# A change to a kernel

A Trainium2 kernel in Tile for eight cores. Each change is traced through the code before it is run; then its result is given, and at the end why.

## The inputs

From the reference program:

~~~python
kernel_name = 'mk_vit_tower_d1_tok_img2048_r4_07efa1'
~~~

The reference program's inputs, by name, type and shape, before any split over the cores:

~~~text
x: bfloat16 [16, 192, 64, 2]
L0_tok_log_dt: bfloat16 [192]
L0_tok_B_ri: bfloat16 [192, 64, 2]
L0_tok_inv_A_real: bfloat16 [192, 64]
L0_tok_A_imag: bfloat16 [192, 64]
L0_attn_W_in: bfloat16 [2048, 512]
L0_attn_conv_w: bfloat16 [1024, 1024]
L0_attn_W_x: bfloat16 [160, 1024]
L0_attn_W_dt: bfloat16 [1024, 128]
L0_attn_b_dt: bfloat16 [1024]
L0_attn_D: bfloat16 [1024]
L0_attn_W_out: bfloat16 [512, 1024]
L0_ffn_W_gate: bfloat16 [16, 512]
L0_ffn_W_qkv: bfloat16 [1536, 512]
~~~

## The kernel

This version passes the check below. Parts that the changes do not touch are left out, as marked.

~~~python
import math
import ml_dtypes
import numpy as np
import concourse.bass as bass
import concourse.tile as tile
from concourse import mybir
F32 = mybir.dt.float32
BF = mybir.dt.bfloat16
U32 = mybir.dt.uint32
AF = mybir.ActivationFunctionType
OP = mybir.AluOpType
AX = mybir.AxisListType
NB = 16
NT = 3
HD = 32
MAGIC = 12582912.0
TWO_PI = 6.2831845
BIG = -1.0e30
SCALE = 1.0 / math.sqrt(32.0)
GROUP = [list(range(8))]
K_ID, K_NID, K_COL, K_DEL, K_IOTA, K_OFF, K_SH, K_CO, K_J1, K_END = 0, 128, 256, 260, 292, 308, 436, 632, 824, 848
def input_shard_spec():
    return {
        "L0_attn_conv_w": (("core_a", "core_b", "hbm"), None),
        "L0_attn_D": (("core_a", "core_b", "hbm"),),
        "L0_attn_W_out": (None, ("core_a", "core_b", "hbm")),
    }
def _ramp():
    c = np.zeros((98, 1024), np.float32)
    for g in range(3):
        for j in range(8):
            c[32 * g + j, j * 128:(j + 1) * 128] = np.arange(128)
    c[96, :] = 1.0
    return c.astype(ml_dtypes.bfloat16)
def _constants():
    c = np.zeros((128, K_END), np.float32)
    c[:, K_ID:K_ID + 128] = np.eye(128)
    c[:, K_NID:K_NID + 128] = -np.eye(128)
    c[:64, K_COL] = -1.0
    c[64:, K_COL] = 1.0
    for hj in range(4):
        for hg in range(4):
            for q in range(8):
                c[hj * 32 + hg * 8 + q, K_DEL + hg * 8 + q] = 1.0
    c[:, K_IOTA:K_IOTA + 16] = np.arange(16)
    c[96, K_OFF:K_OFF + 64] = 0.25
    c[97, K_OFF + 64:K_OFF + 128] = 0.25
    for t in range(1, 3):
        o = K_SH + 98 * (t - 1)
        for g in range(3):
            for j in range(8):
                c[32 * g + 8 * t + j, o + 32 * g + j] = 1.0
        c[96, o + 96] = c[97, o + 97] = 1.0
    for g in range(3):
        for j in range(24):
            for s in range(2):
                for m in range(4):
                    c[32 * g + j, K_CO + s * 96 + j * 4 + m] = 128 * m
            c[32 * g + j, K_J1 + j] = 1.0
    c[96, K_CO:K_CO + 96] = 1.0
    c[97, K_CO + 96:K_CO + 192] = 1.0
    return c.astype(ml_dtypes.bfloat16)
def _masks():
    m = np.zeros((128, 388), np.float32)
    for hj in range(4):
        for h in range(2):
            for r in range(32):
                x = 32 * h + r
                m[32 * hj + r, 64 * h:64 * h + x] = BIG
                m[32 * hj + r, 128 + 64 * h + x + 1:192 + 64 * h] = BIG
                m[32 * hj + r, 256 + 64 * h + x] = 1.0
        for g in range(4):
            m[32 * hj + g, 384 + g] = 1.0
    return m.astype(ml_dtypes.bfloat16)
class Op:
    __slots__ = ("eng", "fn", "deps", "banks", "prio", "tab", "left", "end", "start", "who", "lag", "stage", "name", "rank")
class Plan:
    ENGINES = ("pe", "act", "dve", "pool", "sp", "net")
    def __init__(self, nbanks):
        self.ops, self.writer, self.readers, self.nbanks = [], {}, {}, nbanks
        self.level = 0
        self.stage = ""
        self.avail = {}
        self.users = {}
        self.last_of = {}
    def op(self, eng, fn, r="", w="", tab=None, lag=0.0, after=()):
        o = Op()
        o.eng = eng if isinstance(eng, dict) else dict([eng])
        o.fn, o.tab, o.lag, o.stage = fn, tab, lag, self.stage
        o.prio = self.level
        o.left, o.end, o.start, o.who, o.rank = 0, None, 0.0, None, 0.0
        o.name = w
        deps, rs, ws = set(after), r.split(), w.split()
        for k in rs + ws:
            if k in self.writer:
                deps.add(self.writer[k])
        for k in ws:
            deps.update(self.readers.get(k, ()))
        for k in ws:
            self.writer[k] = o
            self.readers[k] = []
        for k in rs:
            if k not in ws:
                self.readers.setdefault(k, []).append(o)
        o.left = max([self.avail.get(k, 0.0) for k in rs + ws] + [0.0])
        o.deps = deps
        o.banks = [k for k in dict.fromkeys(rs + ws) if k[0] == "@"]
        for b in o.banks:
            self.users.setdefault(b, []).append(o)
        self.ops.append(o)
        return o
    @staticmethod
    def hop(a, b):
        if a == b:
            return {"pe": 0.0, "dve": 0.11, "act": 0.06, "pool": 0.03}.get(a, 0.0)
        return 0.2 if a == "pe" or b == "pe" else 0.15
    def ranks(self):
        for o in reversed(self.ops):
            o.rank += min(o.eng.values()) + o.lag
            for d in o.deps:
                d.rank = max(d.rank, o.rank + 0.15)
    def order(self, quota, windows, rounds):
        self.ranks()
        for o in self.ops:
            o.rank -= o.prio
        best, chains = None, {o: o.rank for o in self.ops}
        for window in windows:
            for o in self.ops:
                o.rank = chains[o]
            for n in range(rounds):
                plan = self.forward(quota, window)
                if plan is None:
                    break
                total = max(o.end + o.lag for o in self.ops)
                print("TOTAL", window, n, total)
                if best is None or total < best[0]:
                    best = (total, plan[0], plan[1], [(o, o.who, o.start, o.end) for o in plan[0]])
                self.backward()
        for o, who, start, end in best[3]:
            o.who, o.start, o.end = who, start, end
        return best[1], best[2]
    def backward(self):
        left = {o: 0 for o in self.ops}
        for o in self.ops:
            for d in o.deps:
                left[d] += 1
        at, free = dict.fromkeys(self.ops, 0.0), dict.fromkeys(self.ENGINES, 0.0)
        ready = [o for o in self.ops if not left[o]]
        while ready:
            first = min(max(at[o], free[o.who]) for o in ready)
            o = max((o for o in ready if max(at[o], free[o.who]) <= first + 0.1), key=lambda o: o.end)
            done = max(at[o], free[o.who]) + o.end - o.start
            free[o.who], o.rank = done, done
            ready.remove(o)
            for d in o.deps:
                at[d] = max(at[d], done + d.lag + self.hop(d.who, o.who))
                left[d] -= 1
                if not left[d]:
                    ready.append(d)
    def forward(self, quota, window):
        for o in self.ops:
            o.end = None
        free = dict.fromkeys(self.ENGINES, 0.0)
        table = "exp"
        bank_free = [0.0] * self.nbanks
        owner, pending = {}, {b: len(u) for b, u in self.users.items()}
        live = {}
        rest, out = list(self.ops), []
        while rest:
            ready = []
            for o in rest:
                if any(d.end is None for d in o.deps):
                    continue
                new = [b for b in o.banks if b not in owner]
                if new:
                    idle = sorted(t for t in bank_free if t is not None)
                    if len(idle) < len(new) or live.get(o.stage, 0) + len(new) > quota.get(o.stage, self.nbanks):
                        continue
                best = None
                for who, cost in o.eng.items():
                    start = max(free[who], o.left)
                    for d in o.deps:
                        start = max(start, d.end + d.lag + self.hop(d.who, who))
                    if new:
                        start = max(start, idle[len(new) - 1] + 0.05)
                    extra = 1.3 if who == "act" and o.tab and o.tab != table else 0.0
                    key = start + (0.0 if "SET" in o.name else extra) + 1.3 * (cost - min(o.eng.values()))
                    if best is None or key < best[0]:
                        best = (key, o, who, start + extra, cost, new)
                ready.append(best)
            if not ready:
                return None
            first = min(ready, key=lambda c: c[0])
            _, o, who, start, cost, new = max((c for c in ready if c[2] == first[2] and c[0] <= first[0] + window), key=lambda c: c[1].rank)
            for b in new:
                i = min((t, n) for n, t in enumerate(bank_free) if t is not None)[1]
                owner[b], bank_free[i] = i, None
                live[o.stage] = live.get(o.stage, 0) + 1
            o.start, o.end, o.who = start, start + cost, who
            free[who] = o.end
            if who == "act" and o.tab:
                table = o.tab
            for b in o.banks:
                pending[b] -= 1
                if not pending[b]:
                    bank_free[owner[b]] = max(u.end for u in self.users[b]) + 0.2
                    live[self.users[b][0].stage] -= 1
            rest.remove(o)
            out.append(o)
        return out, owner
def c_act(n):
    return 0.055 + n * 0.000833
def c_dve(n, x=1):
    return 0.065 + n * 0.00105 / x
def c_pe(count, n):
    return count * max(n / 1950.0 + 0.001, 0.03)
def kernel(tc, ins, outs):
    nc = tc.nc
    out = outs[0]
    pe, act, dve, pool, sp = nc.tensor, nc.scalar, nc.vector, nc.gpsimd, nc.sync
    ET = mybir.EngineType
    SYNC = mybir.DependencyInfo(mybir.DependencyClass.Sync, mybir.DependencyReason.DATA)
    wz_done = []
    cst_d = nc.inline_tensor(_constants(), name="cst_tab")
    rmp_d = nc.inline_tensor(_ramp(), name="rmp_tab")
    msk_d = nc.inline_tensor(_masks(), name="msk_tab")
    pid = sp.partition_id()
    gid = pool.partition_id()
    P1, G1 = bass.ds(pid, 1), bass.ds(gid, 1)
    with (
        tc.sbuf_pool(name="w", bufs=1) as wp,
        tc.psum_pool(name="ps", bufs=1) as psp,
    ):
        def sb(shape, dt, name, tag=None):
            return wp.tile(shape, dt, name=name, tag=tag) if tag else wp.tile(shape, dt, name=name)
        wzT = sb([128, 8, 4, 128], BF, "wzT")
        wcT = sb([128, 8, 4, 128], BF, "wcT")
        woT = sb([128, 8, 512], BF, "woT")
        wkv = sb([128, 8, 4, 2, 64], BF, "wkv")
        wq = sb([128, 8, 4, 64], BF, "wq")
        xr = [sb([128, 512], BF, f"xr{t}") for t in range(NT)]
        hr = [sb([128, 512], BF, f"hr{t}") for t in range(NT)]
        ev = [sb([128, 8, 512], BF, f"ev{t}") for t in range(NT - 1)]
        evh = [sb([128, 8, 256], BF, f"evh{h}") for h in range(2)]
        shared = [wzT[:], wcT[:], woT[:], wkv[:], wq[:]] + [x[:] for x in xr + hr + ev + evh]
        pl = sb([24, 1], BF, "pl")
        pm = sb([24, 64], BF, "pm")
        pa = sb([24, 64], BF, "pa")
        pbi = sb([24, 64, 2], BF, "pbi")
        cst = sb([128, K_END], BF, "cst")
        lph = sb([98, 128], BF, "lph")
        lmg = sb([56, 128], BF, "lmg")
        convN = sb([128, 1024], BF, "convN", tag="slot3")
        win = sb([128, 8, 512], BF, "win", tag="slot1")
        dbc = sb([128, 128], BF, "dbc")
        wzN = sb([128, 512], BF, "wzN")
        woN = sb([128, 4, 128], BF, "woN")
        wqN = sb([128, 512], BF, "wqN")
        wvN = sb([64, 512], BF, "wvN")
        wgN = sb([16, 512], BF, "wgN")
        mk = sb([128, 388], BF, "mk")
        rmp = sb([98, 1024], BF, "rmp", tag="slot2")
        lphs = [lph, sb([98, 128], BF, "lph_1"), sb([98, 128], BF, "lph_2")]
        lmgs = [lmg, sb([56, 128], BF, "lmg_1"), sb([56, 128], BF, "lmg_2")]
        xc = [sb([128, 128], BF, f"xc{t}") for t in range(NT)]
        act.dma_start(out=cst[:], in_=cst_d[:, :])
        act.dma_start(out=rmp[:], in_=rmp_d[:, :])
        xv = ins["x"].rearrange("c (t j p) n r -> p t c j (n r)", t=3, j=8)
        def load_x(eng, one, t):
            eng.dma_start(out=xc[t][:], in_=xv[one, t].rearrange("o c j f -> (o c) j f"))
        sp.dma_start(out=pl[:], in_=ins["L0_tok_log_dt"].rearrange("(j p o) -> p j o", p=8, o=1)[P1].rearrange("a j o -> (a j) o"))
        sp.dma_start(out=pm[:], in_=ins["L0_tok_A_imag"].rearrange("(j p) n -> p j n", p=8)[P1].rearrange("a j n -> (a j) n"))
        sp.dma_start(out=pa[:], in_=ins["L0_tok_inv_A_real"].rearrange("(j p) n -> p j n", p=8)[P1].rearrange("a j n -> (a j) n"))
        pool.dma_start(out=pbi[:], in_=ins["L0_tok_B_ri"].rearrange("(j p) n r -> p j n r", p=8)[G1].rearrange("a j n r -> (a j) n r"))
        load_x(sp, P1, 0)
        wrows = ins["L0_attn_W_in"].rearrange("(r p) f -> r p f", p=128)
        sp.dma_start(out=wzN[:], in_=wrows[bass.ds(pid + 8, 1)].rearrange("o p f -> (o p) f"))
        sp.dma_start(out=convN[:], in_=ins["L0_attn_conv_w"][:, :])
        ones = sb([128, 512], BF, "ones")
        dve.memset(ones[:], 1.0)
        nhalf = sb([128, 1], F32, "nhalf")
        dve.memset(nhalf[:], -0.5)
        dve.memset(lph[:], 0.0)
        dve.memset(lmg[:], 0.0)
        winv = ins["L0_attn_W_in"][0:1024, :].rearrange("(a p) f -> p a f", p=128)
        qv = ins["L0_ffn_W_qkv"].rearrange("(s r p) f -> r s p f", s=3, r=8)
        ident = cst[:, K_ID:K_ID + 128]
        delta = cst[:, K_DEL:K_DEL + 32]
        iota = sb([128, 16], F32, "iota")
        plan = Plan(7)
        op = plan.op
        plan.avail.update({
            "cst": 3.0, "pl": 3.4, "pm": 3.8, "pa": 4.0, "pbi": 4.5, "xc0": 4.6, "lph": 1.0, "lmg": 1.0,
            "rmp": 3.6, "wzN": 5.4, "convN": 6.4})
        banks = {}
        def T(k):
            return banks[k]
        def named(name, shape, dt=F32):
            t = sb(shape, dt, name)
            return t
        cc_box = []
        def gather(dst, src, sem, pattern="R p f -> S p R f"):
            return cc_box[0].remote_dma_broadcast_einops(dst, src, remote_sem=cc_box[0].sems[sem], repeat=pattern)
        def send(items, sem, r, w, us, swap=False):
            def fn(e):
                tot = 0
                for dst, src, pat in items:
                    if swap:
                        tot += cc_box[0].remote_dma_broadcast_einops(dst, src, remote_sem=cc_box[0].sems[sem], rearrange=pat, sizes={"b": 2, "j": 8})
                    else:
                        tot += gather(dst, src, sem, pat)
                cc_box[0].wait_inc(cc_box[0].sems[sem], tot, acquire=[a for a, _, _ in items_full])
            items_full = [(d, s, p) for d, s, p in items]
            op(("pool", 0.12 * len(items)), fn, r, w + "_sent order")
            op(("net", us), None, w + "_sent", w, lag=1.0)
        ALL = "R p f -> S p R f"
        def any_(n, x=1):
            return {"act": c_act(n), "dve": c_dve(n, x)}
        def copy(e, dst, src):
            if e is act:
                return act.activation(dst, src, AF.Copy)
            return e.tensor_copy(dst, src)
        plan.stage, plan.level = "tok", 0
        dtv, ea = named("dtv", [24, 1]), named("ea", [24, 64])
        op(("act", 0.1), lambda e: act.activation(dtv[:], pl[:], AF.Exp), "pl", "dtv", tab="exp")
        def load(dst, src, name, kb, after="", eng="act"):
            def fn(e):
                d = e.dma_start(out=dst, in_=src)
                if e is sp:
                    tc.add_manual_dep(d.ins, wz_done[0].ins.name, SYNC, reason="the first exchange goes first")
            op((eng, 0.06 if eng == "act" else 0.4), fn, after, name + "_go")
            op(("net", kb / 340.0), None, name + "_go", name, lag=1.4)
        op(("act", 0.15), lambda e: act.activation(ea[:], pa[:], AF.Exp), "pa", "ea", tab="exp")
        load(win[:, 0:4], winv[:, 0:4], "win0", 512, "ea")
        load(win[:, 4:8], winv[:, 4:8], "win1", 512, "win0_go")
        ti0, ki, ti, lam = named("ti0", [24, 64]), named("ki", [24, 64]), named("ti", [24, 64]), named("lam", [24, 64])
        op(("dve", 0.16), lambda e: dve.tensor_scalar(ti0[:], pm[:], dtv[:], 1.0 / (2.0 * math.pi), OP.mult, OP.mult), "pm dtv", "ti0")
        op(("dve", 0.13), lambda e: dve.tensor_scalar(ki[:], ti0[:], MAGIC, -MAGIC, OP.add, OP.add), "ti0", "ki")
        op(("dve", 0.13), lambda e: dve.tensor_tensor(ti[:], ti0[:], ki[:], OP.subtract), "ti0 ki", "ti")
        op(("pool", 0.1), lambda e: pool.tensor_copy(lph[96:98, :], cst[96:98, K_OFF:K_OFF + 128]), "cst", "lph")
        def pieces(eng, src, dst, n, nm, dn, cp, sub):
            cur, ck = src[:], nm
            e_ = {"dve": dve, "pool": pool}[eng]
            for g in range(n):
                G = slice(32 * g, 32 * g + 24)
                op((eng, cp), lambda e, G=G, cur=cur: e_.tensor_copy(dst[G].rearrange("p (d n) -> p d n", d=2), cur.unsqueeze(1).to_broadcast([24, 2, 64])), ck, f"{dn}{g}")
                if g < n - 1:
                    N = slice(32 * g + 32, 32 * g + 56)
                    r = named(f"{nm}r{g}", [128, 64])
                    op((eng, sub), lambda e, r=r, cur=cur, G=G, N=N: e_.tensor_tensor(r[N], cur, dst[G, 0:64], OP.subtract), f"{ck} {dn}{g}", f"{nm}r{g}")
                    cur, ck = r[N], f"{nm}r{g}"
        pieces("dve", ti, lph, 3, "ti", "lph", 0.17, 0.135)
        op(("pool", 0.2), lambda e: pool.tensor_tensor(lam[:], ea[:], dtv[:].to_broadcast([24, 64]), OP.mult), "ea dtv", "lam")
        pieces("pool", lam, lmg, 2, "lam", "lmg", 0.25, 0.2)
        LPHS = {0: "lph lph0 lph1 lph2", 1: "lph_1", 2: "lph_2"}
        LMGS = {0: "lmg lmg0 lmg1", 1: "lmg_1", 2: "lmg_2"}
        def shift(t):
            def fn(e):
                sh = cst[0:98, K_SH + 98 * (t - 1):K_SH + 98 * t]
                pe.matmul(T(f"@sh{t}")[0:98, 0:128], lhsT=sh, rhs=lph[:], start=True, stop=True)
                pe.matmul(T(f"@sh{t}")[0:56, 128:256], lhsT=sh[0:56, 0:56], rhs=lmg[:], start=True, stop=True)
            op(("pe", 0.15), fn, f"{LPHS[0]} {LMGS[0]} cst me eaT mg00 mg01", f"@sh{t}")
            op({"dve": 0.2, "act": 0.16}, lambda e: copy(e, lphs[t][:], T(f"@sh{t}")[0:98, 0:128]), f"@sh{t}", f"lph_{t}")
            op({"dve": 0.2, "act": 0.16}, lambda e: copy(e, lmgs[t][:], T(f"@sh{t}")[0:56, 128:256]), f"@sh{t}", f"lmg_{t}")
        mg, sn, e2 = {}, {}, {}
        for t in range(NT):
            for hf in range(2):
                mg[t, hf] = sb([128, 512], BF, f"mg{t}{hf}")
                sn[t, hf] = sb([128, 512], BF, f"sn{t}{hf}")
                e2[t, hf] = sb([128, 4, 128], BF, f"e2{t}{hf}")
        nident = cst[:, K_NID:K_NID + 128]
        def phase(t):
            for hf in range(2):
                k = f"{t}{hf}"
                rm = rmp[:, hf * 512:hf * 512 + 512]
                op(("pe", 0.23), lambda e, rm=rm, k=k: pe.matmul(T("@u" + k)[:], lhsT=lphs[t][:], rhs=rm, start=True, stop=True), f"{LPHS[t]} rmp", "@u" + k)
                kk = sb([128, 512], BF, f"kk{k}", tag="kk" + k[1])
                op(("dve", 0.605), lambda e, kk=kk, k=k: dve.tensor_scalar(kk[:], T("@u" + k)[:], MAGIC, -MAGIC, OP.add, OP.add), "@u" + k, "kk" + k[1])
                def fv(e, kk=kk, rm=rm, k=k):
                    pe.matmul(T("@f" + k + "_")[:], lhsT=lphs[t][:], rhs=rm, start=True, stop=False)
                    pe.matmul(T("@f" + k + "_")[:], lhsT=nident, rhs=kk[:], start=False, stop=True)
                op(("pe", 0.45), fv, f"{LPHS[t]} rmp kk{k[1]} cst", "@f" + k + "_")
        def magn(t, after=""):
            for hf in range(2):
                k = f"{t}{hf}"
                op(("pe", 0.23), lambda e, hf=hf, k=k: pe.matmul(T("@m" + k)[:], lhsT=lmgs[t][:], rhs=rmp[0:56, hf * 512:hf * 512 + 512], start=True, stop=True), f"{LMGS[t]} rmp {after}", "@m" + k)
                op(("act", 0.48), lambda e, hf=hf, k=k: act.activation(mg[t, hf][:], T("@m" + k)[:], AF.Exp, scale=-1.0), "@m" + k, "mg" + k, tab="exp")
        def sines(t):
            for hf in range(2):
                k = f"{t}{hf}"
                op(("act", 0.48), lambda e, hf=hf, k=k: act.activation(sn[t, hf][:], T("@f" + k + "_")[:], AF.Sin, scale=TWO_PI), f"@f{k}_ me eaT mg00 mg01", "sn" + k, tab="sin")
        def fine(t, engs):
            for hf in range(2):
                k = f"{t}{hf}"
                op(engs, lambda e, hf=hf: e.tensor_tensor(e2[t, hf][:].rearrange("p j l -> p (j l)"), sn[t, hf][:], mg[t, hf][:], OP.mult), f"sn{k} mg{k}", "e2" + k)
        me, ke, se = named("me", [128, 192]), sb([128, 384], BF, "ke"), named("se", [128, 384])
        CO = cst[0:98, K_CO:K_CO + 192].rearrange("p (s jm) -> p s jm", s=2).unsqueeze(3).to_broadcast([98, 2, 96, 2])
        CM = cst[0:56, K_CO:K_CO + 96].unsqueeze(2).to_broadcast([56, 96, 2])
        def coarse(v, lhs, n, extra):
            k = lhs.shape[0]
            v = v[:, 0:192 * n].rearrange("p (s a e) -> p s a e", s=n, e=2)
            pe.matmul(v, lhsT=lhs, rhs=(CO if n == 2 else CM.unsqueeze(1)), start=True, stop=False)
            j1 = cst[0:k, K_J1:K_J1 + 24].unsqueeze(1).unsqueeze(3).to_broadcast([k, n, 24, 4])
            pe.matmul(v[:, :, :, 1].rearrange("p s (j m) -> p s j m", m=4), lhsT=lhs, rhs=j1, start=False, stop=extra is None)
            if extra is not None:
                pe.matmul(v.rearrange("p s a e -> p (s a e)"), lhsT=nident, rhs=extra, start=False, stop=True)
        op(("pe", 0.1), lambda e: coarse(T("@cm"), lmg[:], 1, None), LMGS[0] + " cst", "@cm")
# ... lines 408 to 413 left out
        def tps(e):
            v = T("@tp")[:, 0:96].rearrange("p (q j) -> p q j", q=4)
            for q, s in enumerate([pa[:], pm[:], pbi[:, :, 0], pbi[:, :, 1]]):
                for h in range(2):
                    pe.matmul(v[64 * h:64 * h + 64, q, :], lhsT=s, rhs=cst[0:24, K_ID:K_ID + 24], start=True, stop=True, tile_position=(0, 64 * h))
# ... lines 419 to 422 left out
        pmT, brT, biT = raw[:, 1, :], raw[:, 2, :], raw[:, 3, :]
        def tt(eng, dst, a, b, o, r, w):
            cost = {"pool": 0.19, "dve": 0.1}[eng]
            op((eng, cost), lambda e: e.tensor_tensor(dst, a, b, o), r, w)
        S = {}
        for n_ in "d1 d2 dd rd t1 t2 t3 t4 rn im rr ris".split():
            S[n_] = named("s_" + n_, [128, 24])
        tt("pool", S["d2"][:], pmT, pmT, OP.mult, "raw", "d2")
        tt("pool", S["t1"][:], biT, pmT, OP.mult, "raw", "t1")
        tt("pool", S["t4"][:], brT, pmT, OP.mult, "raw", "t4")
        tt("pool", S["d1"][:], eaT[:], eaT[:], OP.mult, "eaT", "d1")
        tt("pool", S["dd"][:], S["d1"][:], S["d2"][:], OP.add, "d1 d2", "dd")
        tt("pool", S["t2"][:], brT, eaT[:], OP.mult, "raw eaT", "t2")
        tt("pool", S["t3"][:], biT, eaT[:], OP.mult, "raw eaT", "t3")
        tt("pool", S["rn"][:], S["t1"][:], S["t2"][:], OP.subtract, "t1 t2", "rn")
        tt("pool", S["im"][:], S["t3"][:], S["t4"][:], OP.add, "t3 t4", "im")
        op(("dve", 0.22), lambda e: dve.reciprocal(S["rd"][:], S["dd"][:]), "dd", "rd")
        for k_, src, f_, H in (("rr", "rn", 2.0, 0), ("rr", "im", -2.0, 64), ("ris", "im", 2.0, 0), ("ris", "rn", -2.0, 64)):
            op(("dve", 0.1), lambda e, k_=k_, src=src, f_=f_, H=H: dve.scalar_tensor_tensor(S[k_][H:H + 64], S[src][H:H + 64], f_, S["rd"][H:H + 64], OP.mult, OP.mult), f"{src} rd", f"{k_}{H}")
        plan.stage, plan.level = "w", 0
        def transposed(name, blocks, dst, r, w):
            n = blocks[0].shape[0]
            def fn(e):
                ps = T("@" + name)
                for i, b in enumerate(blocks):
                    pe.transpose(ps[:, i * n:(i + 1) * n], b, cst[0:n, K_ID:K_ID + n])
            op(("pe", 0.4), fn, r + " cst", "@" + name)
            def fc(e):
                r_ = copy(e, dst, T("@" + name)[:, 0:n * len(blocks)])
                if name == "wzt":
                    wz_done.append(r_)
            op(any_(n * len(blocks), 2), fc, "@" + name, w)
        bf_banks = {"@wzt", "@cvt0", "@cvt1", "@wot", "@wkt", "@wqt", "@wgt"}
        wz_my = sb([128, 4, 128], BF, "wz_my")
        transposed("wzt", [wzN[:, k * 128:(k + 1) * 128] for k in range(4)], wz_my[:].rearrange("p k i -> p (k i)"), "wzN", "wz_my")
        send([(wzT[:].rearrange("p r k i -> p r (k i)"), wz_my[:].rearrange("p k i -> p (k i)"), ALL)], 0, "wz_my", "wzT", 2.9)
        convT = sb([128, 8, 128], BF, "convT", tag="pth2")
        for h in range(2):
            transposed(f"cvt{h}", [convN[:, (4 * h + k) * 128:(4 * h + k + 1) * 128] for k in range(4)], convT[:, 4 * h:4 * h + 4].rearrange("p k i -> p (k i)"), "convN", f"convT{h}")
        load(dbc[:], ins["L0_attn_D"][:].partition_broadcast(128), "dbc", 60, "wzT_sent", "sp")
        load(woN[:], ins["L0_attn_W_out"].rearrange("(a p) f -> p a f", p=128), "woN", 250, "wzT_sent", "sp")
        for s in range(2):
            load(wqN[64 * s:64 * s + 64, :], qv[P1, s + 1].rearrange("o p f -> (o p) f"), f"wqN{s}", 64, "woN_go", "sp")
        load(wvN[:], qv[P1, 0].rearrange("o p f -> (o p) f"), "wvN", 64, "woN_go", "sp")
        for t in (1, 2):
            load(xc[t][:], xv[P1, t].rearrange("o c j f -> (o c) j f"), f"xc{t}", 60, "woN_go", "sp")
        load(wgN[:], ins["L0_ffn_W_gate"][:, :], "wgN", 16, "woN_go", "sp")
        load(mk[:], msk_d[:, :], "mk", 83, "woN_go", "sp")
        wo_my = sb([128, 512], BF, "wo_my")
        transposed("wot", [woN[:, a, :] for a in range(4)], wo_my[:], "woN", "wo_my")
        for kh in range(2):
            def fold(e, kh=kh):
                for h in range(4):
                    for k in range(4 * kh, 4 * kh + 4):
                        pe.matmul(T("@wc")[:, h * 128:(h + 1) * 128], lhsT=win[:, k, h * 128:(h + 1) * 128], rhs=convT[:, k, :], start=k == 0 and h == 0, stop=k == 7 and h == 3)
            op(("pe", 1.2), fold, f"win{kh} convT{kh}", "@wc")
        wc_my = sb([128, 4, 128], BF, "wc_my")
        op(("dve", 0.605), lambda e: dve.scalar_tensor_tensor(wc_my[:], T("@wc")[:].rearrange("p (h i) -> p h i", h=4), 0.5, dbc[:].unsqueeze(1).to_broadcast([128, 4, 128]), OP.mult, OP.mult), "@wc dbc", "wc_my")
        send([(wcT[:].rearrange("p r k i -> p r (k i)"), wc_my[:].rearrange("p k i -> p (k i)"), ALL)], 2, "wc_my", "wcT", 2.9)
        send([(woT[:], wo_my[:], ALL)], 1, "wo_my", "woT", 2.9)
        wkv_my = sb([128, 4, 2, 64], BF, "wkv_my")
        transposed("wkt", [wqN[:, k * 128:(k + 1) * 128] for k in range(4)], wkv_my[:].rearrange("p k s i -> p (k s i)"), "wqN0 wqN1", "wkv_my")
        send([(wkv[:].rearrange("p r k s i -> p r (k s i)"), wkv_my[:].rearrange("p k s i -> p (k s i)"), ALL)], 3, "wkv_my", "wkv", 2.9)
        wq_my = sb([128, 4, 64], BF, "wq_my")
        transposed("wqt", [wvN[:, k * 128:(k + 1) * 128] for k in range(4)], wq_my[:].rearrange("p k i -> p (k i)"), "wvN", "wq_my")
        send([(wq[:].rearrange("p r k i -> p r (k i)"), wq_my[:].rearrange("p k i -> p (k i)"), ALL)], 4, "wq_my", "wq", 1.5)
        wgT = sb([128, 4, 16], BF, "wgT")
        transposed("wgt", [wgN[:, k * 128:(k + 1) * 128] for k in range(4)], wgT[:].rearrange("p k i -> p (k i)"), "wgN", "wgT")
        op(("pool", 0.14), lambda e: pool.tensor_copy(iota[:], cst[:, K_IOTA:K_IOTA + 16]), "cst", "iota")
        plan.stage, plan.level = "tok", 0
        tch = named("tch", [128, 1])
# ... lines 494 to 496 left out
        EA, EB = named("EA", [128, 192]), named("EB", [128, 192])
# ... lines 498 to 505 left out
        RR = S["rr"][:].unsqueeze(2).to_broadcast([128, 24, 4])
        RI = S["ris"][:].unsqueeze(2).to_broadcast([128, 24, 4])
        D_A, D_B = DA[:].rearrange("p (j m) -> p j m", m=4), DB[:].rearrange("p (j m) -> p j m", m=4)
# ... lines 509 to 512 left out
        EPQ = {"dve": 0.17, "pool": 0.28}
# ... lines 514 to 517 left out
        def layernorm(bank, nm):
            st, mv, ve, rs = named(nm + "st", [128, 6]), named(nm + "mv", [128, 2]), named(nm + "ve", [128, 1]), named(nm + "rs", [128, 1])
            xn = sb([128, 512], BF, nm + "xn", tag="xnA" if nm[0] == "A" else "xn" + nm)
            xk = "xnA" if nm[0] == "A" else "xn" + nm
            op(("dve", 0.6), lambda e: dve.bn_stats(st[:], T(bank)[:]), bank, nm + "st")
            op(("dve", 0.075), lambda e: dve.bn_aggr(mv[:], st[:]), nm + "st", nm + "mv")
            op(("dve", 0.07), lambda e: dve.tensor_scalar(ve[:], mv[:, 1:2], 1e-5, None, OP.add), nm + "mv", nm + "ve")
            op(("pool", 0.505), lambda e: pool.tensor_tensor(rs[:], ve[:], nhalf[:], OP.pow), nm + "ve", nm + "rs")
            nr = named(nm + "nr", [128, 1])
            if nm != "A0":
                op(("pool", 0.12), lambda e: pool.tensor_scalar(nr[:], mv[:, 0:1], rs[:], -1.0, OP.mult, OP.mult), f"{nm}mv {nm}rs", nm + "nr")
            def norm(e):
                if e is act:
                    act.activation(xn[:], T(bank)[:], AF.Identity, scale=rs[:], bias=nr[:])
                else:
                    dve.tensor_scalar(xn[:], T(bank)[:], mv[:, 0:1], rs[:], OP.subtract, OP.mult)
            if nm == "A0":
                op(("dve", 0.72), norm, f"{bank} {nm}mv {nm}rs", xk)
            else:
                op({"dve": 0.72, "act": 0.665}, norm, f"{bank} {nm}mv {nm}rs {nm}nr", xk)
            return xn, xk
        def flipped(xn, xk, nm):
            xT = named(nm + "T", [128, 4, 128], BF)
            pk = "@" + nm + "p"
            bf_banks.add(pk)
            def tr(e):
                for k in range(4):
                    pe.transpose(T(pk)[:, k * 128:(k + 1) * 128], xn[:, k * 128:(k + 1) * 128], ident)
            op(("pe", c_pe(4, 128)), tr, xk, pk)
            op(any_(512, 2), lambda e: copy(e, xT[:].rearrange("p k t -> p (k t)"), T(pk)[:]), pk, nm + "T")
            return xT
        hT, lnT = {}, {}
        def tok(t):
            xr = xc[t][:].rearrange("p (n r) -> p r n", r=2)
            ak, hk, nk_ = f"@a{t}", f"@hT{t}", f"@h{t}"
            def fa(e):
                for s in range(2):
                    for half in range(2):
                        pe.matmul(T(ak)[64 * half:64 * half + 64, s * 128:(s + 1) * 128], lhsT=xr[:, half ^ s, :], rhs=ident, start=True, stop=True, tile_position=(0, 64 * half))
            op(("pe", 0.3), fa, f"xc{t} cst", ak)
            if t == 0:
                asrc, akey = (lambda: T(ak)), ak
            else:
                a_sb = sb([128, 256], BF, f"a_sb{t}")
                op(("act", 0.27), lambda e: act.activation(a_sb[:], T(ak)[:, 0:256], AF.Copy), ak, f"a_sb{t}")
                asrc, akey = (lambda: a_sb), f"a_sb{t}"
            ms = []
            for s, F_ in ((0, Ptv), (1, Qtv)):
                m = sb([128, 8, 4, NB], BF, f"mm{t}{s}")
                op(("dve", 0.605) if t == 0 else {"dve": 0.605, "pool": 1.2}, lambda e, s=s, F_=F_, m=m: e.tensor_tensor(
                    m[:],
                    asrc()[:, s * 128:(s + 1) * 128].rearrange("p (c j) -> p j c", j=8).unsqueeze(2).to_broadcast([128, 8, 4, NB]),
                    F_[:, 8 * t:8 * t + 8, :].unsqueeze(3).to_broadcast([128, 8, 4, NB]),
                    OP.mult), f"{akey} {'PQ'[s]}t", f"mm{t}{s}")
                ms.append(m)
            def fh(e):
                for j in range(8):
                    for s in range(2):
                        pe.matmul(T(hk)[:, j * 64:(j + 1) * 64], lhsT=e2[t, j // 4][:, j % 4, :], rhs=ms[s][:, j].rearrange("p l c -> p (l c)"), start=s == 0, stop=s == 1)
# ... lines 577 to 580 left out
            def fn(e):
                for l in range(4):
                    pe.matmul(T(nk_)[:, l * 128:(l + 1) * 128], lhsT=h[:, l, :], rhs=ident, start=True, stop=True)
# ... lines 584 to 590 left out
        MOVE = "R (S b j) f -> S (b j R) f"
        def mixer(t):
# ... lines 593 to 597 left out
                def fz(e, hf=hf, zk=zk):
                    for i in range(4):
                        for kk in range(4):
                            pe.matmul(T(zk)[:, i * 128:(i + 1) * 128], lhsT=wzT[:, 4 * hf + i, kk, :], rhs=lnT[t][:, kk, :], start=kk == 0, stop=kk == 3)
                def fx(e, hf=hf, xk=xk):
                    for i in range(4):
                        for kk in range(4):
                            pe.matmul(T(xk)[:, i * 128:(i + 1) * 128], lhsT=wcT[:, 4 * hf + i, kk, :], rhs=lnT[t][:, kk, :], start=kk == 0, stop=kk == 3)
# ... lines 606 to 612 left out
            def fo0(e):
                for l in range(4):
                    pe.matmul(T(ok)[:, l * 128:(l + 1) * 128], lhsT=hT[t][:, l, :], rhs=ident, start=l == 0, stop=False)
                for i in range(4):
                    pe.matmul(T(ok)[:], lhsT=yz[:, i, :], rhs=woT[:, i, :], start=False, stop=False)
            def fo1(e):
                for i in range(4, 8):
                    pe.matmul(T(ok)[:], lhsT=yz[:, i, :], rhs=woT[:, i, :], start=False, stop=i == 7)
# ... lines 621 to 624 left out
            xn, xk = layernorm(ok, f"B{t}")
            send([(xr[t][:], xn[:], MOVE)], 5 + t, xk, f"xr{t}", 0.37, True)
            op(("act", 0.48), lambda e: act.activation(h1[:], T(ok)[:], AF.Copy), ok, f"h1{t}")
            send([(hr[t][:], h1[:], MOVE)], 8 + t, f"h1{t}", f"hr{t}", 0.37, True)
            l2Ts[t] = flipped(xr[t], f"xr{t}", f"B{t}")
        def keys(t):
            l2T = l2Ts[t]
            LK = f"B{t}T"
            def fg(e):
                for k in range(4):
                    pe.matmul(T(f"@g{t}")[:, 0:16], lhsT=l2T[:, k, :], rhs=wgT[:, k, :], start=k == 0, stop=k == 3)
# ... lines 636 to 650 left out
                def fkv(e, s=s, bk=bk):
                    for k in range(4):
                        pe.matmul(T(bk)[:].rearrange("p (r i) -> p r i", r=8), lhsT=l2T[:, k, :], rhs=wkv[:, :, k, s, :], start=k == 0, stop=k == 3)
                op(("pe", c_pe(4, 512)), fkv, f"{LK} wkv", bk)
                op(("dve", 0.605), lambda e, s=s, bk=bk: dve.tensor_tensor(kvm[:, :, s, :], T(bk)[:].rearrange("p (h d) -> p h d", d=HD), ind[:, s, :].unsqueeze(2).to_broadcast([128, 16, HD]), OP.mult), f"{bk} ind{s}{t}", f"kvm{t}{s}")
            def fks(e):
                for h in range(16):
                    pe.matmul(T(f"@ks{t}")[:, 0:64], lhsT=ident, rhs=kvm[:, h].rearrange("p s d -> p (s d)"), start=h == 0, stop=h == 15)
# ... lines 659 to 664 left out
            def fq(e):
                for g in range(4):
                    for k in range(4):
                        for e_ in range(2):
                            pe.matmul(T(f"@q{t}")[64 * e_:64 * e_ + 64, g * 128:(g + 1) * 128], lhsT=wq[:, 2 * g + e_, k, :], rhs=l2T[:, k, :], start=k == 0, stop=k == 3, tile_position=(0, 64 * e_))
            op(("pe", 1.17), fq, f"{LK} wq", f"@q{t}")
            qT = sb([128, 4, 128], BF, f"qT{t}")
            op(any_(512), lambda e: copy(e, qT[:].rearrange("p g x -> p (g x)"), T(f"@q{t}")[:]), f"@q{t}", f"qT{t}")
            qTs[t] = qT
        BANKED = [(hj, slice(32 * hj, 32 * hj + 32), b, slice(64 * b, 64 * b + 64)) for hj in range(4) for b in range(2)]
        def attention(t):
# ... lines 676 to 680 left out
            for gi, us in enumerate(groups):
                nu, new = len(us), us[-1] == t
                part = named(f"nmp{t}{gi}", [128, 4, 4]) if len(groups) > 1 else nmx
                parts.append(part)
                kr = " ".join(f"kT{u}" for u in us)
                for pair in range(2):
                    bks = {hj: f"@s1{t}_{gi}{hj}" for hj in (2 * pair, 2 * pair + 1)}
                    def fs(e, us=us, nu=nu, new=new, bks=bks):
                        v = {hj: T(b)[:, 0:256 * nu].rearrange("p (g u k) -> p g u k", g=4, u=nu) for hj, b in bks.items()}
                        for g in range(4):
                            for hj, R, b, H in BANKED:
                                if hj in bks:
                                    pe.matmul(v[hj][H, g].rearrange("p u k -> p (u k)"), lhsT=qT[R, g, H], rhs=kTs[R, b, us[0]:us[0] + nu, :].rearrange("p u k -> p (u k)"), start=g == 0, stop=not new and g == 3, tile_position=(32 * hj, 64 * b))
                        if new:
                            for h in range(2):
                                for hj, R, b, H in BANKED:
                                    if hj in bks:
                                        pe.matmul(v[hj][H, :, nu - 1, :], lhsT=mk[R, 64 * h:64 * h + 64], rhs=mk[R, 256 + 64 * h:320 + 64 * h].unsqueeze(1).to_broadcast([32, 4, 64]), start=False, stop=h == 1, tile_position=(32 * hj, 64 * b))
                    op(("pe", 0.15 + 0.1 * nu + (0.27 if new else 0.0)), fs, f"qT{t} {kr} mk", " ".join(bks.values()))
                    for hj, bk in bks.items():
                        op(("dve", c_dve(256 * nu)), lambda e, hj=hj, bk=bk, part=part, nu=nu: dve.tensor_reduce(part[:, hj, 0:4], T(bk)[:, 0:256 * nu].rearrange("p (g k) -> p g k", g=4), AX.X, OP.max, negate=True), bk, f"nmx{t}_{gi}{hj}")
                        nms.append(f"nmx{t}_{gi}{hj}")
            if len(groups) > 1:
                op(("dve", 0.08), lambda e: dve.tensor_tensor(nmx[:, :, 0:4], parts[0][:], parts[1][:], OP.min), " ".join(nms), f"nmx{t}")
                nms = [f"nmx{t}"]
            bf_banks.add(f"@nt{t}")
            op(("pe", 0.07), lambda e: pe.transpose(T(f"@nt{t}")[:, 0:128], nmx[:].rearrange("p a b -> p (a b)"), ident), " ".join(nms) + " cst", f"@nt{t}")
            dm = sb([128, 4, 128], BF, f"dm{t}", tag=f"dm{t}")
            op(("dve", 0.605), lambda e: dve.tensor_tensor(dm[:], T(f"@nt{t}")[:, 0:128].unsqueeze(1).to_broadcast([128, 4, 128]), mk[:, 384:388].unsqueeze(2).to_broadcast([128, 4, 128]), OP.mult), f"@nt{t} mk", f"dm{t}")
            pts = {}
            for gi, us in enumerate(groups):
                nu, new = len(us), us[-1] == t
                pt = sb([128, 4, nu, 4, 64], BF, f"pt{t}{gi}", tag={"00": "slot3", "10": "slot1", "20": "slot2", "21": "pth2"}[f"{t}{gi}"])
                kr = " ".join(f"kT{u}" for u in us)
                for pair in range(2):
                    bks = {hj: f"@s2{t}_{gi}{hj}" for hj in (2 * pair, 2 * pair + 1)}
                    def fs2(e, us=us, nu=nu, new=new, bks=bks):
                        v = {hj: T(b)[:, 0:256 * nu].rearrange("p (u g q) -> p u g q", g=4, u=nu) for hj, b in bks.items()}
                        for ui in range(nu):
                            for hj, R, b, H in BANKED:
                                if hj in bks:
                                    pe.matmul(v[hj][H, ui], lhsT=ones[R, 0:64], rhs=dm[R, :, H], start=ui == 0, stop=False, tile_position=(32 * hj, 64 * b))
                        for ui, u in enumerate(us):
                            for hj, R, b, H in BANKED:
                                if hj in bks:
                                    pe.matmul(v[hj][H, ui], lhsT=kTs[R, b, u, :], rhs=qT[R, :, H], start=False, stop=not new and ui == nu - 1, tile_position=(32 * hj, 64 * b))
                        if new:
                            for h in range(2):
                                for hj, R, b, H in BANKED:
                                    if hj in bks:
                                        pe.matmul(v[hj][H, nu - 1], lhsT=mk[R, 128 + 64 * h:192 + 64 * h], rhs=mk[R, 256 + 64 * h:320 + 64 * h].unsqueeze(1).to_broadcast([32, 4, 64]), start=False, stop=h == 1, tile_position=(32 * hj, 64 * b))
                    op(("pe", (0.32 if new else 0.05) + 0.28 * nu), fs2, f"qT{t} {kr} dm{t} mk", " ".join(bks.values()))
                    for hj, bk in bks.items():
                        op(("act", c_act(256 * nu)), lambda e, hj=hj, pt=pt, bk=bk, nu=nu: act.activation(pt[:, hj].rearrange("p u g q -> p (u g q)"), T(bk)[:, 0:256 * nu], AF.Exp, scale=SCALE), bk, f"pt{t}_{gi}{hj}", tab="exp")
                        for ui, u in enumerate(us):
                            pts[u, hj] = (pt[:, hj, ui], f"pt{t}_{gi}{hj}")
            yk = [f"@y{t}0", f"@y{t}1"]
            for n, hj in enumerate(range(4)):
                def fy(e, n=n, hj=hj):
                    yv = [T(y)[:, 0:264].rearrange("p (g j d) -> p g j d", g=2, j=4) for y in yk]
                    for u in range(t + 1):
                        for g in range(4):
                            for b in range(2):
                                H = slice(64 * b, 64 * b + 64)
                                pe.matmul(yv[g // 2][H, g % 2, hj, :], lhsT=pts[u, hj][0][H, g, :], rhs=vs[u][H, :], start=n == 0 and u == 0 and g % 2 == 0, stop=n == 3 and u == t and g % 2 == 1, tile_position=(64 * b, 64 * b))
                op(("pe", 0.16 * (t + 1)), fy, " ".join(pts[u, x][1] for u in range(t + 1) for x in range(hj, max(hj, 2) + 1)) + " " + " ".join(f"vs{u}" for u in range(t + 1)), " ".join(yk))
            rden, y1, ot = named(f"rden{t}", [128, 16]), sb([128, 512], BF, f"y1{t}", tag="y1"), sb([128, 512], BF, f"ot{t}")
            ov = out[:, :, :].rearrange("(r b) (t p) f -> t b p r f", b=2, t=NT)
            for h in range(2):
                yv = lambda h=h: T(yk[h])[:, 0:264].rearrange("p (n d) -> p n d", d=33)
                C = slice(256 * h, 256 * h + 256)
                op(("dve", 0.12), lambda e, h=h, yv=yv: dve.reciprocal(rden[:, 8 * h:8 * h + 8], yv()[:, :, 32]), yk[h], f"rden{t}{h}")
                op(("dve", 0.335), lambda e, h=h, yv=yv, C=C: dve.tensor_tensor(y1[:, C].rearrange("p (n d) -> p n d", d=HD), yv()[:, :, 0:32], rden[:, 8 * h:8 * h + 8].unsqueeze(2).to_broadcast([128, 8, HD]), OP.mult), f"{yk[h]} rden{t}{h}", f"y1{h}")
                op(("dve", 0.2), lambda e, C=C: dve.tensor_tensor(ot[:, C], y1[:, C], hr[t][:, C], OP.add), f"y1{h} hr{t}", f"ot{t}{h}")
            halves = [0, 1] if t == 2 else [None]
            for h in halves:
                C = slice(0, 512) if h is None else slice(256 * h, 256 * h + 256)
                e_ = ev[t][:] if h is None else evh[h][:]
                send([(e_, ot[:, C], ALL)], 11 + t + (h or 0), f"ot{t}0 ot{t}1" if h is None else f"ot{t}{h}", f"ev{t}{h}", 2.9 if h is None else 1.5)
                for b in range(2):
                    op(("sp", 0.1), lambda e, C=C, e_=e_, b=b: sp.dma_start(out=ov[t, b][:, :, C], in_=e_[64 * b:64 * b + 64]), f"ev{t}{h}", f"out{t}{h}{b}_go")
                    op(("net", 1.57 if h is None else 0.79), None, f"out{t}{h}{b}_go", f"out{t}{h}{b}", lag=1.5)
        def set_stage(s, lv):
            plan.stage, plan.level = s, lv
        set_stage("tok", 0); tok(0)
        set_stage("m", 0); mixer(0)
        set_stage("k", 0); keys(0)
        set_stage("tok", 4)
        for t in (1, 2):
            shift(t)
        for t in (1, 2):
            phase(t)
        for t in (1, 2):
            sines(t)
        op(("act", 0.06), lambda e: act.activation(tch[:], nhalf[:], AF.Exp), "sn10 sn11 sn20 sn21", "EXPSET", tab="exp")
        for t in (1, 2):
            set_stage("tok", 4 + 2 * t)
            magn(t, "sn10 sn11 sn20 sn21")
            fine(t, {"pool": 1.15, "dve": 0.335})
        for t in (1, 2):
            set_stage("tok", 4 * t); tok(t)
            set_stage("m", 4 * t); mixer(t)
            set_stage("k", 0); keys(t)
        for t in range(NT):
            set_stage("a", t); attention(t)
        order, owner = plan.order({"tok": 4, "w": 2, "m": 3, "k": 2, "a": 6}, (0.1, 0.2, 0.3, 0.5, 0.7, 1.0), 8)
        handles = {"pe": pe, "act": act, "dve": dve, "pool": pool, "sp": sp, "net": None}
        idle = psp.tile([128, 128], F32, name="idle", tag="idle")
        last = [0.8]
        def keep_warm(o):
            gap, each = o.start - last[0], 0.107 if o.start < 5.2 else 0.06
            for _ in range(max(0, int((gap - 0.12) * (0.95 if o.start < 16 else 0.6) / each))):
                pe.matmul(idle[:], lhsT=ones[:, 0:128], rhs=ones[:, 0:128], start=True, stop=True)
            last[0] = o.end
        def issue(o):
            if o.who == "pe":
                keep_warm(o)
            for b in o.banks:
                if b not in banks:
                    dt = BF if b in bf_banks else F32
                    banks[b] = psp.tile([128, 512], dt, name="b_" + b[1:], tag=f"bank{owner[b]}")
            if o.fn is not None:
                o.fn(handles[o.who])
        with tc.manual_schedule(engines={ET.PE, ET.Activation, ET.DVE, ET.Pool}):
            with tc.collective(replica_groups=GROUP, shared_outs=shared, sems=15) as cc:
                cc_box.append(cc)
                for o in order:
                    issue(o)
~~~

## The check

Each version is built for the chip and then run in the instruction-level simulator with its race detector on. The run must end, and the outputs must be finite and agree with the reference within bounds. A version can fail by a data race, a semaphore race, a deadlock, NaN or inf, wrong values, a read of memory that it has not written, or a refusal by the build. The simulator fills memory that was never written with NaN and refuses most reads of bytes that still belong to an earlier tile. Tile gives a tile its slot at its first write; tiles of one tag take their slots in the order in which the code first writes them, while other ready work may be reordered; a deadlock over slots is found when the kernel is built.

## Change 1, to the kernel above

~~~diff
--- before.py
+++ after.py
@@ -4,6 +4,7 @@
 import concourse.bass as bass
 import concourse.tile as tile
 from concourse import mybir
+from concourse.libnrt import PhysicalAddress, get_dma_mask_from_physical, logical_to_physical_core_id
 F32 = mybir.dt.float32
 BF = mybir.dt.bfloat16
 U32 = mybir.dt.uint32
@@ -208,6 +209,18 @@
             rest.remove(o)
             out.append(o)
         return out, owner
+def gather_to_first(tc, cc, items, stores):
+    for arm in tc.SwitchCoreId([mybir.EngineType.Pool, mybir.EngineType.SP], n=512):
+        rank = arm.logical % 8
+        cores = [logical_to_physical_core_id(arm.logical - rank + r, arm.node_id_4, trn_type="TRN2") for r in range(8)]
+        masks = [get_dma_mask_from_physical(c, cores[0]) for c in cores]
+        to = PhysicalAddress.from_phys(cores[0], node_id=arm.node_id_4)
+        for sem, dst, src in items:
+            cc.remote_dma(dst[:, rank], src, remote_sem=cc.sems[sem], pid=to.pnc, routing_id=to.rid, dma_engine_mask=masks[rank])
+            if rank == 0:
+                cc.wait_inc(cc.sems[sem], sum(bin(m).count("1") for m in masks), acquire=[dst])
+        for dst, src in stores if rank == 0 else []:
+            tc.nc.sync.dma_start(out=dst, in_=src)
 def c_act(n):
     return 0.055 + n * 0.000833
 def c_dve(n, x=1):
@@ -298,7 +311,7 @@
         def named(name, shape, dt=F32):
             t = sb(shape, dt, name)
             return t
-        cc_box = []
+        cc_box, finals, stores = [], [], []
         def gather(dst, src, sem, pattern="R p f -> S p R f"):
             return cc_box[0].remote_dma_broadcast_einops(dst, src, remote_sem=cc_box[0].sems[sem], repeat=pattern)
         def send(items, sem, r, w, us, swap=False):
@@ -756,9 +769,12 @@
             for h in halves:
                 C = slice(0, 512) if h is None else slice(256 * h, 256 * h + 256)
                 e_ = ev[t][:] if h is None else evh[h][:]
-                send([(e_, ot[:, C], ALL)], 11 + t + (h or 0), f"ot{t}0 ot{t}1" if h is None else f"ot{t}{h}", f"ev{t}{h}", 2.9 if h is None else 1.5)
+                def fsend(e, sem=11 + t + (h or 0), e_=e_, ot=ot, C=C):
+                    finals.append((sem, e_, ot[:, C]))
+                op(("pool", 0.12), fsend, f"ot{t}0 ot{t}1" if h is None else f"ot{t}{h}", f"ev{t}{h}_sent order")
+                op(("net", 0.5 if h is None else 0.3), None, f"ev{t}{h}_sent", f"ev{t}{h}", lag=1.0)
                 for b in range(2):
-                    op(("sp", 0.1), lambda e, C=C, e_=e_, b=b: sp.dma_start(out=ov[t, b][:, :, C], in_=e_[64 * b:64 * b + 64]), f"ev{t}{h}", f"out{t}{h}{b}_go")
+                    op(("sp", 0.1), lambda e, C=C, e_=e_, b=b: stores.append((ov[t, b][:, :, C], e_[64 * b:64 * b + 64])), f"ev{t}{h}", f"out{t}{h}{b}_go")
                     op(("net", 1.57 if h is None else 0.79), None, f"out{t}{h}{b}_go", f"out{t}{h}{b}", lag=1.5)
         def set_stage(s, lv):
             plan.stage, plan.level = s, lv
@@ -806,3 +822,4 @@
                 cc_box.append(cc)
                 for o in order:
                     issue(o)
+                gather_to_first(tc, cc, finals, stores)
~~~

### Trace

1. Hunks in order.
- Import: adds `PhysicalAddress`, `get_dma_mask_from_physical`, `logical_to_physical_core_id`. Host-side names, no memory.
- `gather_to_first`: a switch over core ids on Pool and SP. It issues remote DMAs into `dst[:, rank]`, a `wait_inc` where `rank == 0`, and stores where `rank == 0`.
- `cc_box, finals, stores`: two host lists.
- `attention`: the `send` of `ot` becomes `finals.append`, and the SP store becomes `stores.append`. It touches `ev0`, `ev1`, `evh0`, `evh1`, `ot0..2`, semaphores 11 to 14 and `out`.
- End of the collective: one call of `gather_to_first` after the `issue` loop.

2. Are the deferred lists complete and correctly bound? `attention(0)` and `attention(1)` have `halves = [None]`, one item each. `attention(2)` has `[0, 1]`, two items. So `finals` holds four entries and `stores` holds eight, two per entry. `fsend` binds `sem`, `e_`, `ot` and `C` as defaults. The store lambda binds `C`, `e_` and `b`; `ov` and `t` belong to one call of `attention` and do not change within it. `halves` rebinds `h`, `C` and `e_`. Closed by `def fsend(e, sem=11 + t + (h or 0), e_=e_, ot=ot, C=C)`.

3. Do the semaphore numbers collide? t=0 gives 11, t=1 gives 12, t=2 with h=0 gives 13 and with h=1 gives 14. Earlier sends use 0 to 4, then 5+t = 5..7 and 8+t = 8..10. The collective has `sems=15`, so 14 is the last legal index. Each of 11 to 14 has one set of senders and one wait.

4. Do the shapes agree? For t=0, `dst[:, rank]` of `ev0` `[128, 8, 512]` is `[128, 512]`, and the source `ot[:, 0:512]` is `[128, 512]`. For t=2, `evh1[:, rank]` is `[128, 256]` and the source is columns 256:512. The old pattern `"R p f -> S p R f"` put sender R at index R of the receiver's second dimension, which is what `dst[:, rank]` names. Rank 0 writes index 0, rank 3 index 3, rank 7 index 7, so all eight slices of the first core's tile are covered without overlap. Both sides are BF16 in SBUF, which DMA can reach.

5. Is `ot` ready when the remote DMA reads it? Each `ot{t}` has its own tile name and no shared tag, so no later tile takes its slot. Both halves are written by `dve.tensor_tensor(ot[:, C], y1[:, C], hr[t][:, C], OP.add)`, issued in the loop. `gather_to_first` follows the loop, so every read of `ot` is traced after its writes, and the read inside `cc.remote_dma` is a traced access of that tile. Deferral lengthens the life of `ot` but hits no reuse.

6. Can rank 0's wait pass early, or never? Its value is `sum(bin(m).count("1") for m in masks)` over eight masks, one per sender, rank 0 itself included. Every arm uses the mask of its own rank, `masks[rank]`, for each of the four items. As an example, if every mask had two bits, each item would deliver 16 in all and the wait would be 16. The Trainium skill's DMA page says a semaphore counts the participating engines and that only the full count means all data landed; the sum follows that rule, provided that `remote_dma` posts one increment per masked engine. The printed lines do not contradict it. Each item has its own semaphore, so increments of one item cannot fill another's count.

7. Can the Pool order deadlock? Rank 0 does send, wait, send, wait over four items. Ranks 1 to 7 send four times without a wait. No sender waits on rank 0 in these lines, so rank 0's first wait for semaphore 11 is met once every other rank reaches its arm. The earlier exchanges still have the same waits on every core. No cycle is visible.

8. Do the SP stores follow the data? `wait_inc(..., acquire=[dst])` names the whole tile in rank 0's arm, and each store reads `e_[64 * b:64 * b + 64]` of the same tile. All acquires precede the stores in the arm's code, and both engines belong to the switch. The read follows the acquire as a tracked dependency.

9. What goes with the removed `send`? On every core the old path did `cc_box[0].wait_inc(... acquire=...)` and then eight `sp.dma_start(out=ov[t, b][:, :, C], ...)`. Every core thus held a full `ev` and wrote its full `out`. Who writes `out` now? The only remaining line is `for dst, src in stores if rank == 0 else []: tc.nc.sync.dma_start(out=dst, in_=src)`.
- Rank 0: eight stores, covering t=0 and t=1 at 512 columns and t=2 at 256 + 256, for b=0 and b=1. That is the whole of `out`.
- Rank 3: `[]`, no store.
- Rank 7: `[]`, no store.
No other printed line names `outs[0]` except `ov`, whose slices go only into `stores`. On seven cores not one byte of `out` is written.

10. Could those seven tensors be filled through another route? Remote DMAs go only to `to.pnc`, the first core, and into `ev`, not `out`. `input_shard_spec` shards three inputs and says nothing of outputs, and no printed line declares that the result lives on the first core alone. The former kernel stored the complete result from each of the eight cores, which fits a replicated output. If the comparison covers every core, seven outputs keep the fill of unwritten memory, which is NaN. If only the first core's copy is compared, step 9 is harmless.

11. Remaining place: can `ev` on ranks 1 to 7 be read unwritten? Their arms never read `ev`; it serves only as a destination address on the peer. The readers are the stores, absent there. No on-chip read of unwritten bytes arises.

12. Weighing. Binding, shapes, semaphore indices, ordering and the first core's coverage close on the printed lines. The left-out lines of `attention` precede the score loops, and the output path is fully printed. One structural loss remains, on every schedule: ranks 1 to 7 never write `out`. Whether it is fatal depends on whose copies are compared, which no line states. The forecast is that unwritten outputs surface as NaN; a pass would rest on the comparison taking only the first core, with the riskiest access then being the store of `ev` closed by `acquire=[dst]`.

Verdict before the run: it produces NaN or inf (chance of passing: 45 in 100).

### Result

The version passed the check.

## Why change 1 passed

A near version read memory that it had not written, or went out of bounds:

~~~text
concourse.bass_interp.WorkerFailure: Worker process crashed during simulation: 2 (exit code 1), 4 (exit code 1), 5 (exit code 1), 6 (exit code 1), 7 (exit code 1), 8 (exit code 1)
Worker 2 raised RuntimeError: Attempt to read data for sbuf tensor ev0_115 (id: 17) accessed memory that's uninitialized
(The other workers' errors are in this exception's `raised`, and on stderr.)
~~~

From that version to this one:

~~~diff
--- before.py
+++ after.py
@@ -210,6 +210,6 @@
             out.append(o)
         return out, owner
-def gather_to_first(tc, cc, items):
-    for arm in tc.SwitchCoreId([mybir.EngineType.Pool], n=512):
+def gather_to_first(tc, cc, items, stores):
+    for arm in tc.SwitchCoreId([mybir.EngineType.Pool, mybir.EngineType.SP], n=512):
         rank = arm.logical % 8
         cores = [logical_to_physical_core_id(arm.logical - rank + r, arm.node_id_4, trn_type="TRN2") for r in range(8)]
@@ -220,4 +220,6 @@
             if rank == 0:
                 cc.wait_inc(cc.sems[sem], sum(bin(m).count("1") for m in masks), acquire=[dst])
+        for dst, src in stores if rank == 0 else []:
+            tc.nc.sync.dma_start(out=dst, in_=src)
 def c_act(n):
     return 0.055 + n * 0.000833
@@ -821,5 +823,3 @@
                 for o in order:
                     issue(o)
-                gather_to_first(tc, cc, finals)
-                for dst, src in stores:
-                    sp.dma_start(out=dst, in_=src)
+                gather_to_first(tc, cc, finals, stores)
~~~

The weakest place is the reading of `ev0`, `ev1`, `evh0` and `evh1`. `cc.remote_dma(dst[:, rank], src, ..., pid=to.pnc, ...)` delivers only to the first core, so these tiles are never filled on the other seven.

The near version ended with `for dst, src in stores:` followed by `sp.dma_start(out=dst, in_=src)`, outside the switch, so all eight cores stored. Its message fits: worker 2 read `ev0_115` "that's uninitialized", and the summary lists workers 2, 4, 5, 6, 7 and 8. Worker 1, likely the first core, is not listed; neither is worker 3, which the message does not explain. It names no store, but those are the only readers of `ev` printed.

Here `for dst, src in stores if rank == 0 else []:` leaves the read only where data arrives, and `mybir.EngineType.SP` in the `SwitchCoreId` list brings SP into the arms. On rank 0, `wait_inc` executes nothing by default; `acquire=[dst]` makes that arm's later reads wait for the announced count. This ordering rule is a settled fact of the tools.

`out` stays unwritten on ranks 1 to 7. The pass shows that the check tolerates this; no printed line states why. What a chip does was not run.

The trace in hindsight. Step 12 went wrong, on a condition that step 10 had left open: "If the comparison covers every core, seven outputs keep the fill of unwritten memory, which is NaN." That every core's copy is compared was assumed. The printed check asks only that the outputs be finite and agree with the reference; it names no comparison per core. `gather_to_first` with `if rank == 0` on both wait and stores gives one complete result, eight stores as counted in steps 2 and 9, and that should have kept the condition from deciding the forecast.

Step 11 closed the real risk, the read of `ev` on ranks 1 to 7, but as a leftover. Step 8 reached the right order. Step 7 is false in wording: rank 0 does not "send, wait, send, wait". `cc.wait_inc` declares a count and does not hold Pool, so the four sends are not separated by waits. Its finding of no deadlock stands.

To carry over. When an all-core exchange becomes a gather to one core, check that every reader of the gathered tile sits in the receiving core's arm, after the `wait_inc` that acquires it. Settle which cores' outputs are compared before treating unwritten copies as a fault.
